# A change to a kernel

A Trainium2 kernel in Tile for eight cores. Each change is traced through the code before it is run; then its result is given, and at the end why.

## The inputs

From the reference program:

~~~python
kernel_name = 'mk_adaln_d1_jaxref_r4_ee35c0'
~~~

The reference program's inputs, by name, type and shape, before any split over the cores:

~~~text
L0_attn_x: bfloat16 [2, 2048, 256]
L0_attn_Wq: bfloat16 [256, 1024]
L0_attn_Wk: bfloat16 [256, 1024]
L0_attn_Wv: bfloat16 [256, 1024]
L0_attn_Wo: bfloat16 [1024, 256]
L0_ffn_g1: bfloat16 [256]
L0_ffn_g2: bfloat16 [256]
L0_ffn_Wq: bfloat16 [256, 256]
L0_ffn_Wkc: bfloat16 [64, 256]
L0_ffn_Wvc: bfloat16 [64, 256]
L0_ffn_Wo: bfloat16 [256, 256]
L0_ffn_Wr: bfloat16 [8, 256]
L0_ffn_expert_bias: bfloat16 [8]
L0_ffn_sW1: bfloat16 [256, 256]
L0_ffn_sW2: bfloat16 [256, 256]
L0_ffn_sW3: bfloat16 [256, 256]
L0_ffn_eW1: bfloat16 [8, 256, 256]
L0_ffn_eW2: bfloat16 [8, 256, 256]
L0_ffn_eW3: bfloat16 [8, 256, 256]
L0_c: bfloat16 [2, 256]
L0_wmod: bfloat16 [256, 1536]
~~~

## The kernel

This version passes the check below. Parts that the changes do not touch are left out, as marked.

~~~python
from contextlib import ExitStack
import numpy as np
import ml_dtypes
import concourse.bass as bass
import concourse.tile as tile
from concourse import mybir
from concourse.libnrt import PhysicalAddress, get_dma_mask_from_physical, logical_to_physical_core_id
from concourse.kernels.custom_comms.mesh import tile_mesh_allgather_device
DT = mybir.dt
F32, BF, F16 = DT.float32, DT.bfloat16, DT.float16
AF = mybir.ActivationFunctionType
ALU = mybir.AluOpType
AX = mybir.AxisListType
GROUPS = [list(range(8))]
SAME = all(
    logical_to_physical_core_id(lg, n, trn_type="TRN2") == logical_to_physical_core_id(lg, n + 2, trn_type="TRN2")
    for lg in range(128)
    for n in range(2)
)
ALL = ("core_a", "core_b", "hbm")
def input_shard_spec():
    return {
        "L0_c": ("core_a", None),
        "L0_ffn_eW1": (ALL, None, None),
        "L0_ffn_eW2": (ALL, None, None),
        "L0_ffn_eW3": (ALL, None, None),
    }
def _tables():
    key = np.arange(128)[:, None]
    qry = np.arange(64)[None, :]
    band = np.where((key >= qry) & (key <= qry + 64), 0.0, -1e30).astype(np.float32)
    bt = np.concatenate([band.T, band.T], 0)
    masks = np.tile(bt[None, :, None, :], (8, 1, 8, 1))
    for r in (0, 4):
        masks[r, :, 0, :64] = -1e30
    return masks.reshape(8 * 128, 1024).astype(ml_dtypes.bfloat16)
def kernel(tc, ins, outs):
    nc = tc.nc
    out = outs[0]
    PS = bass.MemoryType.PSUM
# ... lines 41 to 48 left out
    with ExitStack() as ctx:
        per = ctx.enter_context(tc.tile_pool(name="per", bufs=1))
        T = lambda name, shape, d: per.tile(shape, d, name=name)
# ... lines 52 to 111 left out
        wrT = T("wrT", [128, 2, 8], BF)
        g32 = T("g32", [128, 2, 2], F32)
        modB = T("modB", [128, 4, 256], F32)
        modC = T("modC", [128, 4], F32)
        x1 = T("x1", [128, 4, 256], F32)
        X = T("X", [128, 4, 256], F32)
# ... lines 118 to 123 left out
        npre = T("npre", [128, 8], F32)
        nc.gpsimd.tensor_tensor(npre[:, 0:1], nhalf[:, 0:1], nhalf[:, 0:1], ALU.mult)
        eye2 = T("eye2", [128, 64], BF)
        den1 = T("den1", [128, 8, 8], F32)
        ones = T("ones", [128, 1], F32)
        nc.vector.memset(ones[:], 1.0)
        FIVE = [mybir.EngineType.PE, mybir.EngineType.Activation, mybir.EngineType.DVE, mybir.EngineType.Pool, mybir.EngineType.SP]
        def in_range(den, n):
            tot = T(f"tot{n}", [128, 1], F32)
            cnt = T(f"cnt{n}", [1, 1], DT.int32)
            def local():
                ok = T(f"ok{n}", [128, n], F32)
                nc.vector.tensor_scalar(ok[:], den, 1e-25, None, ALU.is_ge)
                nc.vector.scalar_tensor_tensor(ok[:], den, 1e30, ok[:], ALU.is_le, ALU.mult)
                nc.vector.reduce_sum(tot[:], ok[:], axis=AX.X)
            def total(pf):
                nc.tensor.matmul(pf, tot[:], ones[:], start=True, stop=True)
                return lambda: nc.vector.tensor_scalar(cnt[:], pf, 128.0 * n - 0.5, None, ALU.is_le)
            return cnt, local, total
        def rsqrt(o, var, eps, w):
            n = var.shape[-1]
            l = w.tile([128, 8], F32, name="lnv")
            nc.vector.tensor_scalar_add(l[:, 0:n], var, eps)
            nc.gpsimd.tensor_tensor(o, l[:, 0:n], nhalf[:, 0:n], ALU.pow)
        kv_mine = T("kv_mine", [128, 1284], BF)
        kv_rest = T("kv_rest", [128, 3, 1284], BF)
        fence = T("fence", [128, 1], F32)
        nc.vector.memset(fence[:], 0.0)
        v16 = kv_mine[:, 1024:1284].bitcast(F16).rearrange("p (j d) -> p j d", d=65)
        def kv_exchange():
            with tc.collective(replica_groups=GROUPS, shared_outs=[kv_rest[:], fence[:]], sems=2) as cc:
                arrived, passed = cc.sems
                met = cc.remote_sem_update_broadcast(passed).ins
                for arm in tc.SwitchCoreId([mybir.EngineType.Pool], n=256 if SAME else 512):
                    rank = arm.logical % 8
                    mine = logical_to_physical_core_id(arm.logical, arm.node_id_4, trn_type="TRN2")
                    free = 0xFFFF
                    for d in (1, 2, 3):
                        mate = (rank // 4) * 4 + (rank + d) % 4
                        ph = logical_to_physical_core_id(arm.logical - rank + mate, arm.node_id_4, trn_type="TRN2")
                        ok = get_dma_mask_from_physical(mine, ph) & free
                        use = sum(1 << e for e in [e for e in range(16) if ok >> e & 1][:5])
                        assert bin(use).count("1") == 5
                        free &= ~use
                        pa = PhysicalAddress.from_phys(ph)
                        cc.remote_dma(
                            kv_rest[:, 3 - d, :], kv_mine[:], remote_sem=arrived, pid=pa.pnc, routing_id=pa.rid,
                            dma_engine_mask=use,
                        )
                cc.wait_inc(arrived, 15, acquire=[kv_rest[:]])
                cc.wait_inc(passed, met.remote_sem_inc(), acquire=[fence[:]])
        ENG = {mybir.EngineType.PE, mybir.EngineType.Activation, mybir.EngineType.DVE}
        with (
            tc.tile_pool(name="w1", bufs=2) as wk,
            tc.tile_pool(name="pA", bufs=1, space=PS) as pp,
            tc.tile_pool(name="a1", bufs=1) as a1,
            tc.manual_schedule(engines=ENG),
        ):
            two = lambda t: pp.tile([128, 2, 512], F32, name=t)
            one = lambda t: pp.tile([128, 512], F32, name=t)
            if True:
                warm = wk.tile([128, 1], F32, name="warm")
                nc.scalar.activation(warm[:], shift2[:], AF.Exp)
                st = wk.tile([128, 5, 6], F32, name="st")
                mv = wk.tile([128, 5, 2], F32, name="mv")
                nc.vector.memset(mv[:], 1.0)
                rs = wk.tile([128, 5], F32, name="rs")
                c32 = wk.tile([128, 2], F32, name="c32")
                s32 = wk.tile([128, 2], F32, name="s32")
                s3 = wk.tile([128, 2, 3], BF, name="s3")
                nc.vector.tensor_copy(c32[:], cT[:])
                nc.scalar.activation(s32[:], c32[:], AF.Exp, scale=-1.0)
                gate = [
                    lambda: nc.vector.tensor_scalar_add(s32[:], s32[:], 1.0),
                    lambda: nc.vector.reciprocal(s32[:], s32[:]),
                    lambda: nc.vector.tensor_mul(s32[:], s32[:], c32[:]),
                    lambda: nc.vector.tensor_copy(s3[:, :, 0], s32[:]),
                    lambda: nc.vector.tensor_sub(s32[:], s32[:], s3[:, :, 0]),
                    lambda: nc.vector.tensor_copy(s3[:, :, 1], s32[:]),
                    lambda: nc.vector.tensor_sub(s32[:], s32[:], s3[:, :, 1]),
                    lambda: nc.vector.tensor_copy(s3[:, :, 2], s32[:]),
                ]
                for j in (1, 2, 3, 4, 0):
# ... lines 207 to 218 left out
                sB = a1.tile([128, 2, 3, 128], BF, name="sB")
                nc.gpsimd.tensor_copy(sB[:], s3[:].unsqueeze(3).to_broadcast([128, 2, 3, 128]))
                pc = one("tr")
                for q in range(4):
                    for k in range(2):
                        nc.tensor.matmul(
                            pc[:, 4 * q : 4 * q + 3], wmod[:, k, q * 128 : q * 128 + 128], s3[:, k, :],
                            start=(k == 0), stop=(k == 1),
                        )
                xn = a1.tile([128, 5, 256], F32, name="xn")
                h32 = xn[:].rearrange("p a b -> p (a b)")[:, 0:1152].rearrange("p (k n) -> p k n", k=2)
                h_hi = a1.tile([128, 2, 576], BF, name="h_hi")
                h_lo = a1.tile([128, 2, 576], BF, name="h_lo")
                hp = [two("A"), two("B")]
                for j in (1, 2, 3, 4, 0):
                    n = 128 if j < 4 else 64
                    nc.vector.tensor_scalar(
                        xn[0:n, j, :], x_u[0:n, j, :], mv[0:n, j, 0:1], rs[0:n, j : j + 1], ALU.subtract, ALU.mult
                    )
                    for k in range(2):
# ... lines 239 to 243 left out
                for k in range(2):
                    flat = hp[k][:].rearrange("p a b -> p (a b)")[:, 0:576]
                    nc.scalar.activation(
                        h32[:, k, :], flat, AF.Identity, scale=modC[:, 2 + k : 3 + k], bias=modC[:, k : k + 1]
                    )
                    nc.vector.tensor_copy(h_hi[:, k, :], h32[:, k, :])
                    nc.vector.tensor_sub(h_lo[:, k, :], h32[:, k, :], h_hi[:, k, :])
                nc.gpsimd.memset(v16[:, :, 64:65], 1.0)
                v_hi = a1.tile([128, 5, 16, 65], BF, name="v_hi")
                v_lo = a1.tile([128, 5, 16, 64], BF, name="v_lo")
                vo_hi = a1.tile([128, 4, 16, 65], BF, name="vo_hi")
                vo_lo = a1.tile([128, 4, 16, 64], BF, name="vo_lo")
                nc.gpsimd.memset(v_hi[:, :, :, 64:65], 1.0)
                for j in range(5):
                    n = 128 if j < 4 else 64
# ... lines 259 to 271 left out
                for j in range(4):
# ... lines 273 to 275 left out
                    nc.sync.dma_start(out=vo_lo[64:128, j], in_=v_lo[0:64, j + 1])
                nc.gpsimd.tensor_copy(g32[:], g12[:])
                ew_mine = a1.tile([128, 3, 2, 256], BF, name="ew_mine")
                def transpose_w(dst, src):
                    pt = pp.tile([128, 2, 256], BF, name="tr")
                    for a in range(2):
                        for b in range(2):
                            nc.tensor.transpose(
                                pt[:, b, a * 128 : a * 128 + 128], src[:, a, b * 128 : b * 128 + 128], idb[:]
                            )
                    nc.vector.tensor_copy(dst, pt[:])
                def transpose_small():
                    pt = pp.tile([128, 2, 256], BF, name="tr")
                    for b in range(2):
                        nc.tensor.transpose(pt[:, b, 0:128], kvraw[:, b * 128 : b * 128 + 128], idb[:])
                        nc.tensor.transpose(pt[:, b, 128:136], wr_raw[:, b * 128 : b * 128 + 128], idb[0:8, 0:8])
                    nc.vector.tensor_copy(wkT[:, :, 0:64], pt[:, :, 0:64])
                    nc.vector.tensor_copy(wkT[:, :, 64:128], pt[:, :, 0:64])
                    nc.vector.tensor_copy(wvT[:], pt[:, :, 64:128])
                    nc.vector.tensor_copy(wrT[:], pt[:, :, 128:136])
                nc.gpsimd.tensor_copy(eye2[0:64, :], idb[0:64, 0:64])
                nc.gpsimd.tensor_copy(eye2[64:128, :], idb[64:128, 64:128])
                fill = [lambda m=m: transpose_w(ew_mine[:, m], eraw[:, m]) for m in range(3)]
                fill += [lambda m=m: transpose_w(swT[:, m], sraw[:, m]) for m in range(5)] + [transpose_small]
                Q, K, PT, OT = {}, {}, {}, {}
                def proj(p):
                    cs = slice(p * 128, p * 128 + 128)
                    pq = one("pq")
                    i = 0
# ... lines 305 to 318 left out
                    q_hi = wk.tile([128, 512], BF, name="q_hi")
                    q_lo = wk.tile([128, 512], BF, name="q_lo")
                    nc.scalar.copy(q_hi[:], pq[:])
                    nc.vector.tensor_sub(q_lo[:], pq[:], q_hi[:])
                    k_hi = wk.tile([128, 576], BF, name="k_hi")
                    k_lo = wk.tile([128, 576], BF, name="k_lo")
# ... lines 325 to 328 left out
                def scores(p):
                    (q_hi, q_lo), (k_hi, k_lo) = Q[p], K[p]
                    S = two("B")
                    for b in range(8):
                        bs = slice(b * 64, b * 64 + 64)
                        ks = slice(b * 64, b * 64 + 128)
                        for ti in range(4):
                            for a in range(2):
                                r = slice(64 * a, 64 * a + 64)
                                lhs, rhs = (
                                    (maskT[r, b, :], eye2[r, :]),
# ... lines 340 to 346 left out
                    P = wk.tile([128, 2, 512], F32, name="P")
                    nc.scalar.activation(P[:], S[:], AF.Exp, scale=0.125)
                    split_p(p, P)
                def split_p(p, P, n=512):
                    P_hi = P[:].rearrange("p a b -> p (a b)").bitcast(BF).rearrange("p (a b t) -> p a b t", a=2, t=2)[:, :, :, 1]
                    P_lo = wk.tile([128, 2, 512], BF, name="P_lo")
                    nc.gpsimd.tensor_sub(P_lo[:, :, 0:n], P[:, :, 0:n], P_hi[:, :, 0:n])
                    PT[p] = (P_hi, P_lo)
                def av(p):
                    P_hi, P_lo = PT[p]
                    O = two("C")
                    for a in range(2):
                        h = 2 * p + a
                        for b2 in range(4):
                            for ti in range(3):
                                for par in range(2):
                                    b = 2 * b2 + par
                                    vh = (vo_hi if par else v_hi)[:, b2, h, :]
                                    vl = (vo_lo if par else v_lo)[:, b2, h, :]
                                    r = slice(64 * par, 64 * par + 64)
                                    bs = slice(b * 64, b * 64 + 64)
                                    lhs, rhs = ((P_hi, vh), (P_hi, vl), (P_lo, vh))[ti]
                                    w = 64 if ti == 1 else 65
# ... lines 370 to 374 left out
                    rd = wk.tile([128, 2, 4, 1], F32, name="rd")
# ... lines 376 to 378 left out
                    o32 = wk.tile([128, 4, 2, 64], F32, name="o32")
# ... lines 380 to 384 left out
                def otr(p):
                    pt2 = one("tr")
                    for i in range(4):
                        nc.tensor.transpose(
                            pt2[:, i * 128 : i * 128 + 128], OT[p][:, i].rearrange("p a d -> p (a d)"), id32[:]
                        )
                    nc.scalar.copy(oT_hi[:, p, :], pt2[:])
                    nc.vector.tensor_sub(oT_lo[:, p, :], pt2[:], oT_hi[:, p, :])
                def exact_attention1():
# ... lines 394 to 400 left out
                    with tc.For_i(0, 2, 1) as w:
                        for dst, src in zip(hh, (h_hi, h_lo)):
                            nc.gpsimd.tensor_copy(dst, src[:, :, bass.ds(w * 256, 320)])
                        nc.gpsimd.tensor_copy(
                            mk.rearrange("p b n -> p (b n)"),
                            maskT[:].rearrange("p b n -> p (b n)")[:, bass.ds(w * 512, 512)],
                        )
                        with tc.For_i(0, 8, 1) as u:
                            for dst, src, d in ((ve_h, v_hi, 65), (ve_l, v_lo, 64), (vo_h, vo_hi, 65), (vo_l, vo_lo, 64)):
                                for j in range(2):
                                    nc.gpsimd.tensor_copy(
                                        dst[:, j].rearrange("p h d -> p (h d)"),
                                        flat(src[:])[:, bass.ds(w * (32 * d) + u * (2 * d) + j * 16 * d, 2 * d)],
# ... lines 414 to 422 left out
                            q_hi = wk.tile([128, 512], BF, name="q_hi")
                            q_lo = wk.tile([128, 512], BF, name="q_lo")
                            k_hi = wk.tile([128, 576], BF, name="k_hi")
                            k_lo = wk.tile([128, 576], BF, name="k_lo")
# ... lines 427 to 429 left out
                            S = two("B")[:, 0, :].rearrange("p (b n) -> p b n", b=4)
                            for b in range(4):
                                bs, ks = slice(b * 64, b * 64 + 64), slice(b * 64, b * 64 + 128)
                                for ti in range(4):
                                    for a in range(2):
                                        r = slice(64 * a, 64 * a + 64)
                                        lhs, rhs = (
                                            (eye2[r, :], mk[r, b, :]),
# ... lines 438 to 444 left out
                            nm = wk.tile([128, 4], F32, name="nm")
                            nc.vector.reduce_max(nm[:], S, axis=AX.X)
                            nc.vector.tensor_scalar(nm[:], nm[:], -0.125, None, ALU.mult)
                            E = wk.tile([128, 2, 512], F32, name="P")[:, 0, :].rearrange("p (b n) -> p b n", b=4)
                            tp = two("C")[:, 0, :].rearrange("p (b n) -> p b n", b=4)
                            for b in range(4):
                                nc.scalar.activation(E[:, b], S[:, b], AF.Exp, scale=0.125, bias=nm[:, b : b + 1])
                                nc.tensor.transpose(tp[:, b], E[:, b], id32[:])
                            P = wk.tile([128, 2, 512], F32, name="P")
# ... lines 454 to 459 left out
                            O = two("A")
                            for a in range(2):
                                for b2 in range(2):
                                    for ti in range(3):
                                        for par in range(2):
                                            vh = (vo_h if par else ve_h)[:, b2, a, :]
                                            vl = (vo_l if par else ve_l)[:, b2, a, :]
                                            r = slice(64 * par, 64 * par + 64)
                                            bs = slice((2 * b2 + par) * 64, (2 * b2 + par) * 64 + 64)
                                            lhs, rhs = ((P_hi, vh), (P_hi, vl), (P_lo, vh))[ti]
                                            nc.tensor.matmul(
# ... lines 471 to 474 left out
                            rd = wk.tile([128, 2, 4, 1], F32, name="rd")
                            nc.vector.reciprocal(rd[:, :, 0:2], Ov[:, :, :, 64:65])
                            o32 = wk.tile([128, 4, 2, 64], F32, name="o32")
# ... lines 478 to 489 left out
                def modulation_rows():
# ... lines 491 to 503 left out
                    for s in (0, 3):
                        sg = wk.tile([128, 256], F32, name="sg")
                        nc.vector.tensor_scalar(sg[:], modB[:, s, :], 0.0, 2.0, ALU.is_ge, ALU.mult)
                        nc.scalar.activation(modB[:, s, :], modB[:, s, :], AF.Abs)
                        nc.vector.tensor_scalar(modB[:, s, :], modB[:, s, :], 0.25, None, ALU.max)
                        nc.vector.scalar_tensor_tensor(
                            modB[:, s, :], sg[:], -1.0, modB[:, s, :], ALU.add, ALU.mult
                        )
                Wo_px = {}
                def wo(p):
                    if p == 0:
                        Wo_px[0] = two("A")
                    for i in range(4):
                        for t, oo in enumerate((oT_hi, oT_lo)):
                            nc.tensor.matmul(
                                Wo_px[0][:, i // 2, (i % 2) * 256 : (i % 2) * 256 + 256],
                                oo[:, p, i * 128 : i * 128 + 128], aWo[:, p, :],
                                start=(p == 0 and t == 0 and i % 2 == 0), stop=(p == 7 and t == 1),
                                skip_group_check=True,
                            )
# ... lines 524 to 544 left out
            if True:
                mv2 = a1.tile([128, 4, 2], F32, name="mv2")
                st2 = a1.tile([128, 4, 6], F32, name="st2")
                ms = a1.tile([128, 4], F32, name="ms")
                rs2 = a1.tile([128, 4], F32, name="rs2")
                rs3 = a1.tile([128, 4], F32, name="rs3")
                n_hi = a1.tile([128, 2, 512], BF, name="n_hi")
                n_lo = a1.tile([128, 2, 512], BF, name="n_lo")
                xr = [xn[:, i, :] for i in range(4)]
                np_ = []
                def ln_a(i):
                    px = Wo_px[0][:, i // 2, (i % 2) * 256 : (i % 2) * 256 + 256]
                    nc.vector.tensor_mul(x1[:, i, :], px, modB[:, 0, :])
                    nc.gpsimd.tensor_add(x1[:, i, :], x1[:, i, :], x_t[:, i, :])
                def ln_a2(i):
                    nc.vector.bn_stats(st2[:, i, :], x1[:, i, :])
                    nc.vector.bn_aggr(mv2[:, i, :], st2[:, i, :])
                    rsqrt(rs2[:, i : i + 1], mv2[:, i, 1:2], 1e-5, wk)
                def ln_b(i):
                    t = wk.tile([128, 256], F32, name="lt")
                    nc.vector.scalar_tensor_tensor(
                        t[:], x1[:, i, :], mv2[:, i, 0:1], modB[:, 2, :], ALU.subtract, ALU.mult
                    )
                    nc.vector.scalar_tensor_tensor(
                        X[:, i, :], t[:], rs2[:, i : i + 1], modB[:, 1, :], ALU.mult, ALU.add
                    )
                    junk = wk.tile([128, 256], F32, name="junk")
                    nc.scalar.activation(
                        junk[:], X[:, i, :], AF.Square, scale=1.0 / 16.0, accum_out=ms[:, i : i + 1]
                    )
                def ln_c(i):
                    rsqrt(rs3[:, i : i + 1], ms[:, i : i + 1], 1e-6, wk)
                def ln_d(i):
                    nc.scalar.activation(xr[i], X[:, i, :], AF.Copy, scale=rs3[:, i : i + 1])
                    for k in range(2):
                        nc.tensor.transpose(
                            np_[k][:, i * 128 : i * 128 + 128], xr[i][:, k * 128 : k * 128 + 128], id32[:]
                        )
                def proj2(dst, w, cols):
                    i = 0
                    for hh in (n_hi, n_lo):
                        for k in range(2):
                            nc.tensor.matmul(dst, w[:, k, cols], hh[:, k, :], start=(i == 0), stop=(i == 3))
                            i += 1
                bad1, local1, total1 = in_range(den1[:].rearrange("p a b -> p (a b)"), 64)
                def to_n():
                    np_[:] = [one("pq"), one("tr")]
                    wo(5)
                    wo(6)
                    otr(7)
                    wo(7)
                    for i in range(9):
                        for d, step in enumerate((ln_a, ln_a2, ln_b, ln_c, ln_d)):
                            if 0 <= i - d < 4:
                                step(i - d)
                        if i == 5:
                            local1()
                        if i == 6:
                            last1 = total1(two("B")[0:1, 0, 0:1])
                        if i == 7:
                            last1()
                    for k in range(2):
                        nc.scalar.activation(n_hi[:, k, :], np_[k][:], AF.Copy, scale=g32[:, 0, k : k + 1])
                        nc.vector.scalar_tensor_tensor(
                            n_lo[:, k, :], np_[k][:], g32[:, 0, k : k + 1], n_hi[:, k, :], ALU.mult, ALU.subtract
                        )
                def to_kv():
                    pk2 = one("pq")
                    proj2(pk2[:], wkT, slice(0, 128))
                    pv2 = two("C")
                    for j in range(4):
                        i = 0
                        for hh in (n_hi, n_lo):
                            for k in range(2):
                                nc.tensor.matmul(
                                    pv2[:, 0, j * 64 : j * 64 + 64], hh[:, k, j * 128 : j * 128 + 128], wvT[:, k, :],
                                    start=(i == 0), stop=(i == 3),
                                )
                                i += 1
                    for c0, c1 in ((0, 128), (128, 512)):
                        nc.scalar.copy(kv_mine[:, c0:c1], pk2[:, c0:c1])
                        nc.vector.tensor_sub(kv_mine[:, 512 + c0 : 512 + c1], pk2[:, c0:c1], kv_mine[:, c0:c1])
                    nc.scalar.copy(v16[:, :, 0:64], pv2[:, 0, 0:256].rearrange("p (j d) -> p j d", d=64))
                def exact_ln():
                    oof = [t[:].rearrange("p a n -> p (a n)") for t in (oT_hi, oT_lo)]
                    x1f, Xf, xtf = (t[:].rearrange("p i d -> p (i d)") for t in (x1, X, x_t))
                    with tc.For_i(0, 4, 1) as i:
                        cs, ts = bass.ds(i * 256, 256), bass.ds(i * 128, 128)
                        px = two("C")
                        n = 0
                        for p in range(8):
                            for oo in oof:
                                nc.tensor.matmul(
                                    px[:, 0, 0:256], oo[:, bass.ds(i * 128 + p * 512, 128)], aWo[:, p, :],
                                    start=(n == 0), stop=(n == 15),
                                )
                                n += 1
                        xs = wk.tile([128, 256], F32, name="lt")
                        nc.vector.tensor_mul(xs[:], px[:, 0, 0:256], modB[:, 0, :])
                        nc.vector.tensor_add(xs[:], xs[:], xtf[:, cs])
                        nc.gpsimd.tensor_copy(x1f[:, cs], xs[:])
                        nc.vector.bn_stats(st2[:, 0, :], xs[:])
                        nc.vector.bn_aggr(mv2[:, 0, :], st2[:, 0, :])
                        rsqrt(rs2[:, 0:1], mv2[:, 0, 1:2], 1e-5, wk)
                        nc.vector.scalar_tensor_tensor(
                            xs[:], xs[:], mv2[:, 0, 0:1], modB[:, 2, :], ALU.subtract, ALU.mult
                        )
                        nc.vector.scalar_tensor_tensor(
                            xs[:], xs[:], rs2[:, 0:1], modB[:, 1, :], ALU.mult, ALU.add
                        )
                        nc.gpsimd.tensor_copy(Xf[:, cs], xs[:])
                        junk = wk.tile([128, 256], F32, name="junk")
                        nc.scalar.activation(junk[:], xs[:], AF.Square, scale=1.0 / 16.0, accum_out=ms[:, 0:1])
                        rsqrt(rs3[:, 0:1], ms[:, 0:1], 1e-6, wk)
                        nc.vector.tensor_scalar(xs[:], xs[:], rs3[:, 0:1], None, ALU.mult)
                        pn = one("tr")
                        for k in range(2):
                            nc.tensor.transpose(pn[:, k * 128 : k * 128 + 128], xs[:, k * 128 : k * 128 + 128], id32[:])
                        for k in range(2):
                            pk_, gk = pn[:, k * 128 : k * 128 + 128], g32[:, 0, k : k + 1]
                            nc.scalar.activation(n_hi[:, k, ts], pk_, AF.Copy, scale=gk)
                            nc.vector.scalar_tensor_tensor(
                                n_lo[:, k, ts], pk_, gk, n_hi[:, k, ts], ALU.mult, ALU.subtract
                            )
                to_n()
                redo1 = nc.values_load(bad1[0:1, 0:1], engines=FIVE, min_val=0, max_val=1)
                with tc.If(redo1 > 0):
                    exact_attention1()
                    exact_ln()
                q2_hi = T("q2_hi", [128, 2, 512], BF)
                q2_lo = T("q2_lo", [128, 2, 512], BF)
                for m in range(2):
                    pq2 = two("AB"[m])
                    proj2(pq2[:, 0, :], swT[:, 3], slice(m * 128, m * 128 + 128))
                    nc.scalar.copy(q2_hi[:, m, :], pq2[:, 0, :])
                    nc.vector.tensor_sub(q2_lo[:, m, :], pq2[:, 0, :], q2_hi[:, m, :])
                to_kv()
                kv_exchange()
        late = ctx.enter_context(tc.tile_pool(name="late", bufs=1))
        L_ = lambda name, shape, d: late.tile(shape, d, name=name)
        o2 = L_("o2", [128, 2, 4, 128], F16)
        X2 = L_("X2", [128, 4, 256], F32)
        R = L_("R", [128, 4, 256], F32)
        xfT = L_("xfT", [128, 2, 512], F16)
        xfl = L_("xfl", [128, 2, 512], F16)
        combT = L_("combT", [8, 512], BF)
        id16 = L_("id16", [128, 128], F16)
        efull = L_("efull", [128, 16], F32)
        nc.gpsimd.tensor_copy(id16[:], idb[:])
        nc.gpsimd.memset(efull[:], float(np.e))
        res = [L_(f"res{h}", [128, 512], BF) for h in range(2)]
        gat = [L_(f"gat{h}", [128, 8, 512], BF) for h in range(2)]
        den2 = L_("den2", [128, 2, 8], F32)
        def to_first(h):
            with tc.collective(replica_groups=GROUPS, shared_outs=[gat[h][:], fence[:]], sems=2) as cc:
                arrived, passed = cc.sems
                met = cc.remote_sem_update_broadcast(passed).ins
                for arm in tc.SwitchCoreId([mybir.EngineType.Pool], n=256 if SAME else 512):
                    phys = lambda r: logical_to_physical_core_id(
                        arm.logical - arm.logical % 8 + r, arm.node_id_4, trn_type="TRN2"
                    )
                    masks = [get_dma_mask_from_physical(phys(r), phys(0)) for r in range(8)]
                    rank = arm.logical % 8
                    pa = PhysicalAddress.from_phys(phys(0))
                    cc.remote_dma(
                        gat[h][:, rank, :], res[h][:], remote_sem=arrived, pid=pa.pnc, routing_id=pa.rid,
                        dma_engine_mask=masks[rank],
                    )
                    if rank == 0:
                        cc.wait_inc(arrived, sum(bin(m).count("1") for m in masks), acquire=[gat[h][:]])
                cc.wait_inc(passed, met.remote_sem_inc(), acquire=[fence[:]])
        KV = [kv_mine[:, :]] + [kv_rest[:, d, :] for d in range(3)]
        of = out.rearrange("b s d -> (b s) d").rearrange("(r i p) d -> p r i d", i=4, p=128)
        with (
            tc.tile_pool(name="w2", bufs=4) as wk,
            tc.tile_pool(name="wg", bufs=1) as wg,
            tc.tile_pool(name="pg", bufs=2, space=PS) as pg,
        ):
            gl = lambda shape, d: pg.tile(shape, d, name="gl")
            def glue(h):
                hs = slice(h * 256, h * 256 + 256)
                hi = slice(2 * h, 2 * h + 2)
                g = {}
                t = lambda name, shape, d=F32: wg.tile(shape, d, name=name)
                def s0():
                    pt = gl([128, 2, 2, 128], F16)
                    for i in range(2):
                        for k in range(2):
                            nc.tensor.transpose(pt[:, i, k, :], o2[:, k, 2 * h + i, :], id16[:])
                    g["oT"] = t("oT", [128, 2, 2, 128], F16)
                    nc.vector.tensor_copy(g["oT"][:], pt[:])
                def s1():
                    px = gl([128, 2, 256], F32)
                    for i in range(2):
# ... lines 739 to 744 left out
                    for i in range(2):
                        junk = t("junk", [128, 256])
                        nc.scalar.activation(
                            junk[:], X2[:, 2 * h + i, :], AF.Square, scale=1.0 / 16.0, accum_out=ms[:, i : i + 1]
                        )
                    nc.gpsimd.tensor_mul(R[:, hi, :], X2[:, hi, :], modB[:, 3:4, :].to_broadcast([128, 2, 256]))
                    nc.gpsimd.tensor_add(R[:, hi, :], R[:, hi, :], x1[:, hi, :])
                    g["ms"] = ms
                def s1b():
                    g["rs"] = t("rs", [128, 2])
                    rsqrt(g["rs"][:], g["ms"][:], 1e-6, wg)
                def s1c():
                    xr = t("xr", [128, 2, 256])
                    for i in range(2):
                        nc.vector.tensor_scalar(
                            xr[:, i, :], X2[:, 2 * h + i, :], g["rs"][:, i : i + 1], None, ALU.mult
                        )
                    g["xr"] = xr
                def s2():
                    pn = gl([128, 2, 256], F32)
                    for i in range(2):
# ... lines 766 to 769 left out
                    for k in range(2):
                        gk = g32[:, 1, k : k + 1]
                        nc.vector.tensor_scalar(xfT[:, k, hs], pn[:, k, :], gk, None, ALU.mult)
                        nc.vector.scalar_tensor_tensor(
                            xfl[:, k, hs], pn[:, k, :], gk, xfT[:, k, hs], ALU.mult, ALU.subtract
                        )
                def s3():
# ... lines 777 to 786 left out
                    L = t("L", [128, 2, 8])
# ... lines 788 to 791 left out
                    Le = t("Le", [128, 2, 8])
                    nc.gpsimd.tensor_tensor(
                        Le[:], efull[:].rearrange("p (a b) -> p a b", a=2), L[:], ALU.pow
                    )
                    g["L"] = Le
                def s3b():
                    L = g["L"]
# ... lines 799 to 804 left out
                        nc.vector.max(t8[:, i, :], L[:, i, :])
                    dw = t("dw", [128, 2, 1])
                    nc.vector.tensor_sub(dw[:], t8[:, :, 0:1], t8[:, :, 1:2])
                    w2_ = t("w2_", [128, 2, 1])
                    nc.gpsimd.tensor_tensor(w2_[:], efull[:, 0:2].unsqueeze(2), dw[:], ALU.pow)
                    g["t8"], g["w2"], g["dw"] = t8, w2_, dw
                def s3c():
                    L, t8, w2_, dw = g["L"], g["t8"], g["w2"], g["dw"]
                    bc = lambda v: v.to_broadcast([128, 2, 8])
                    comb = t("comb", [128, 2, 8])
                    nc.vector.tensor_scalar_add(w2_[:], w2_[:], 1.0)
                    nc.vector.reciprocal(w2_[:], w2_[:])
                    nc.vector.tensor_scalar(dw[:], w2_[:], -2.0, 1.0, ALU.mult, ALU.add)
                    nc.vector.tensor_tensor(comb[:], L[:], bc(t8[:, :, 0:1]), ALU.is_equal)
                    nc.vector.tensor_mul(comb[:], comb[:], bc(dw[:]))
                    nc.vector.tensor_add(comb[:], comb[:], bc(w2_[:]))
                    nc.vector.tensor_tensor(L[:], L[:], bc(t8[:, :, 1:2]), ALU.is_ge)
                    nc.vector.tensor_mul(comb[:], comb[:], L[:])
                    g["comb"] = comb
                def s4():
                    pct = gl([8, 256], F32)
                    for i in range(2):
                        nc.tensor.transpose(pct[:, i * 128 : i * 128 + 128], g["comb"][:, i, :], id32[:])
                    nc.vector.tensor_copy(combT[:, hs], pct[:])
                return dict(s0=s0, s1=s1, s1b=s1b, s1c=s1c, s2=s2, s3=s3, s3b=s3b, s3c=s3c, s4=s4)
            G0, G1 = glue(0), glue(1)
            with (
                tc.tile_pool(name="ps2", bufs=2, space=PS) as pb,
                tc.tile_pool(name="po2", bufs=1, space=PS) as po,
                tc.manual_schedule(engines=ENG),
            ):
                plan0 = {2: ("s0",), 4: ("s1",), 6: ("s1b", "s1c"), 8: ("s2",), 10: ("s3",), 12: ("s3b",), 14: ("s3c",), 16: ("s4",)}
                for h in range(2):
                    hs = slice(h * 256, h * 256 + 256)
                    O2 = po.tile([128, 2, 512], F32, name="O2")
                    Ps = {}
                    def sc2(kt):
                        src = KV[kt // 4]
                        kc = (kt % 4) * 128
                        S = pb.tile([128, 2, 2, 256], F32, name="S2")
                        for m in range(2):
                            for ti, (ko, qq) in enumerate(((0, q2_hi), (0, q2_lo), (512, q2_hi))):
                                for a in range(2):
                                    r = slice(64 * a, 64 * a + 64)
                                    nc.tensor.matmul(
                                        S[:, a, m, :], src[r, ko + kc : ko + kc + 128], qq[r, m, hs],
                                        start=(ti == 0), stop=(ti == 2),
                                    )
                        P = wk.tile([128, 2, 2, 256], BF, name="P2")
                        nc.scalar.activation(P[:], S[:], AF.Exp, scale=0.125, bias=shift2[:, 0:1])
                        Ps[kt] = P
                    def av2(kt):
                        P = Ps[kt]
                        vv = KV[kt // 4][:, 1024:1284].bitcast(F16)[:, (kt % 4) * 65 : (kt % 4) * 65 + 65]
                        for a in range(2):
                            for m in range(2):
                                for i in range(2):
                                    n = 2 * m + i
                                    nc.tensor.matmul(
                                        O2[:, a, n * 65 : n * 65 + 65], P[:, a, m, i * 128 : i * 128 + 128], vv,
                                        start=(kt == 0 and n == 0), stop=(kt == 15), skip_group_check=True,
                                    )
                    for kt in range(0, 18, 2):
                        for j in (kt, kt + 1):
                            if j < 16:
                                sc2(j)
                        for j in (kt - 2, kt - 1):
                            if j >= 0:
                                av2(j)
                        if h == 1:
                            for name in plan0.get(kt, ()):
                                G0[name]()
                        elif kt in (6, 10):
                            nc.vector.memset(gat[kt == 10][:], 0.0)
                    Ov = O2[:, :, 0:260].rearrange("p a (m i d) -> p a m i d", i=2, d=65)
                    rd = wk.tile([128, 2, 2, 2], F32, name="rd2")
                    nc.vector.reciprocal(rd[:], Ov[:, :, :, :, 64])
                    nc.vector.tensor_copy(den2[:, h].rearrange("p (a m i) -> p a m i", a=2, m=2), Ov[:, :, :, :, 64])
                    o2v = o2[:, :, 2 * h : 2 * h + 2, :].rearrange("p m i (a d) -> p a m i d", a=2)
                    for a in range(2):
                        for m in range(2):
                            nc.vector.tensor_mul(
                                o2v[:, a, m], Ov[:, a, m, :, 0:64], rd[:, a, m].unsqueeze(2).to_broadcast([128, 2, 64])
                            )
            with (
                tc.tile_pool(name="ph", bufs=2, space=PS) as ph,
                tc.tile_pool(name="py", bufs=2, space=PS) as py,
                tc.manual_schedule(engines=ENG),
            ):
                order = [8] + list(range(8))
                gs, cbs = {}, {}
                Ys = [py.tile([128, 2, 256], F32, name="Y") for _ in range(2)]
                def weights(e):
                    if e == 8:
                        return swT[:, 0], swT[:, 1], swT[:, 2]
                    v = ewT[:, e, :].rearrange("p (m k n) -> p m k n", m=3, k=2)
                    return v[:, 0], v[:, 1], v[:, 2]
                def combine(h, e):
                    cb = gl([128, 2, 256], F32)
                    for j in range(2):
                        nc.tensor.matmul(
                            cb[:, j, :], selr[:, e + j, :], combT[:, h * 256 : h * 256 + 256], start=True, stop=True
                        )
                    if (h, e) not in cbs:
                        cbs[h, e] = cbs[h, e + 1] = wk.tile([128, 2, 256], BF, name="cbs")
                    nc.scalar.copy(cbs[h, e][:], cb[:])
                def hidden(h, e, W=None):
                    W1, W3 = W or weights(e)[0:2]
                    hh = ph.tile([128, 2, 2, 256], F32, name="hh")
# ... lines 914 to 920 left out
                    sl = wk.tile([128, 2, 256], BF, name="sl")
# ... lines 922 to 924 left out
                    if (h, e) not in gs:
                        gs[h, e] = wk.tile([128, 2, 256], BF, name="gg")
                    nc.vector.tensor_mul(gs[h, e][:], hh[:, 1], sl[:])
                def down(h, e):
                    W2 = weights(e)[2]
                    gg = gs[h, e]
                    for i in range(2):
                        for k in range(2):
                            nc.tensor.matmul(
                                Ys[h][:, i, :], gg[:, k, i * 128 : i * 128 + 128], W2[:, k, :],
                                start=(e == 8 and k == 0 and i == 0), stop=(e == 7 and k == 1),
                                skip_group_check=True,
                            )
                def finish(h):
                    ff = wk.tile([128, 2, 256], F32, name="ff")
                    rv = res[h][:].rearrange("p (i d) -> p i d", d=256)
                    nc.vector.tensor_mul(ff[:], Ys[h][:], modB[:, 3:4, :].to_broadcast([128, 2, 256]))
                    nc.vector.tensor_add(rv, ff[:], R[:, 2 * h : 2 * h + 2, :])
                def send(h):
                    to_first(h)
                    for r in range(8):
                        nc.sync.dma_start(
                            out=of[:, r, 2 * h : 2 * h + 2],
                            in_=gat[h][:, r, :].rearrange("p (i d) -> p i d", d=256),
                        )
                def experts(h, n):
                    if n < 9:
                        hidden(h, order[n])
                    if n % 2 == 0 and n < 8:
                        combine(h, n)
                    if n:
                        down(h, order[n - 1])
                def exact_attention2():
                    o2f = o2[:].rearrange("p m i d -> p (m i d)")
                    qz = wg.tile([128, 2, 8, 2, 128], BF, name="eqz")
                    nc.vector.memset(qz[:], 0.0)
                    for a in range(2):
                        r = slice(64 * a, 64 * a + 64)
                        for z, t in enumerate((q2_hi, q2_lo)):
                            nc.vector.tensor_copy(
# ... lines 965 to 967 left out
                    with tc.For_i(0, 16, 1) as c:
                        SS = [ph.tile([128, 2, 2, 256], F32, name="hh") for _ in range(2)]
                        mx = wg.tile([128, 2], F32, name="emx")
# ... lines 971 to 981 left out
                        nm = wg.tile([128, 1], F32, name="enm")
                        nc.vector.tensor_max(nm[:], mx[:, 0:1], mx[:, 1:2])
                        nc.vector.tensor_scalar(nm[:], nm[:], -0.125, None, ALU.mult)
                        P = wg.tile([128, 2, 1024], BF, name="eP")
                        PT_ = wg.tile([128, 16, 128], BF, name="ePT")
                        for z in range(2):
                            nc.scalar.activation(
                                P[:, z, :], SS[z][:].rearrange("p a b c -> p (a b c)"), AF.Exp, scale=0.125,
                                bias=nm[:, 0:1],
                            )
# ... lines 992 to 995 left out
                        O = gl([128, 65], F32)
                        for kt in range(16):
                            vv = KV[kt // 4][:, 1024:1284].bitcast(F16)[:, (kt % 4) * 65 : (kt % 4) * 65 + 65]
                            nc.tensor.matmul(O[:], PT_[:, kt, :], vv, start=(kt == 0), stop=(kt == 15))
                        rd = wg.tile([128, 1], F32, name="erd")
                        nc.vector.reciprocal(rd[:], O[:, 64:65])
                        nc.vector.tensor_scalar(
                            o2f[:, bass.ds(c * 64, 64)], O[:, 0:64], rd[:, 0:1], None, ALU.mult
                        )
                bad2, local2, total2 = in_range(den2[:].rearrange("p a b -> p (a b)"), 16)
                plan1 = {0: ("s0",), 1: ("s1",), 2: ("s1b",), 3: ("s1c", "s2"), 4: ("s3",), 6: ("s3b",), 7: ("s3c",), 8: ("s4",)}
                for n in range(10):
                    experts(0, n)
# ... lines 1009 to 1017 left out
                with tc.If(redo2 > 0):
# ... lines 1019 to 1028 left out
                    with tc.For_i(0, 8, 1) as e:
# ... lines 1030 to 1036 left out
                        cbs[0, 0] = wk.tile([128, 2, 256], BF, name="cbs")
                        nc.scalar.copy(cbs[0, 0][:, 0, :], cb[:])
                        w1 = [wg.tile([128, 2, 256], BF, name=f"ew{m}") for m in range(2)]
                        for m in range(2):
                            for k in range(2):
                                nc.gpsimd.tensor_copy(w1[m][:, k, :], part(m)[k])
                        hidden(0, 0, (w1[0], w1[1]))
                        gg, W2 = gs[0, 0], part(2)
# ... lines 1045 to 1059 left out
~~~

## The check

Each version is built for the chip and then run in the instruction-level simulator with its race detector on. The run must end, and the outputs must be finite and agree with the reference within bounds. A version can fail by a data race, a semaphore race, a deadlock, NaN or inf, wrong values, a read of memory that it has not written, or a refusal by the build. The simulator fills memory that was never written with NaN and refuses most reads of bytes that still belong to an earlier tile. Tile gives a tile its slot at its first write; tiles of one tag take their slots in the order in which the code first writes them, while other ready work may be reordered; a deadlock over slots is found when the kernel is built.

## Change 1, to the kernel above

~~~diff
--- before.py
+++ after.py
@@ -587,6 +587,14 @@
                             nc.tensor.matmul(dst, w[:, k, cols], hh[:, k, :], start=(i == 0), stop=(i == 3))
                             i += 1
                 bad1, local1, total1 = in_range(den1[:].rearrange("p a b -> p (a b)"), 64)
+                def ln_e(h):
+                    c = slice(h * 256, h * 256 + 256)
+                    for k in range(2):
+                        gk = g32[:, 0, k : k + 1]
+                        nc.scalar.activation(n_hi[:, k, c], np_[k][:, c], AF.Copy, scale=gk)
+                        nc.vector.scalar_tensor_tensor(
+                            n_lo[:, k, c], np_[k][:, c], gk, n_hi[:, k, c], ALU.mult, ALU.subtract
+                        )
                 def to_n():
                     np_[:] = [one("pq"), one("tr")]
                     wo(5)
@@ -597,17 +605,15 @@
                         for d, step in enumerate((ln_a, ln_a2, ln_b, ln_c, ln_d)):
                             if 0 <= i - d < 4:
                                 step(i - d)
+                        if i == 7:
+                            ln_e(0)
                         if i == 5:
                             local1()
                         if i == 6:
                             last1 = total1(two("B")[0:1, 0, 0:1])
                         if i == 7:
                             last1()
-                    for k in range(2):
-                        nc.scalar.activation(n_hi[:, k, :], np_[k][:], AF.Copy, scale=g32[:, 0, k : k + 1])
-                        nc.vector.scalar_tensor_tensor(
-                            n_lo[:, k, :], np_[k][:], g32[:, 0, k : k + 1], n_hi[:, k, :], ALU.mult, ALU.subtract
-                        )
+                    ln_e(1)
                 def to_kv():
                     pk2 = one("pq")
                     proj2(pk2[:], wkT, slice(0, 128))
@@ -671,6 +677,8 @@
                 with tc.If(redo1 > 0):
                     exact_attention1()
                     exact_ln()
+                to_kv()
+                kv_exchange()
                 q2_hi = T("q2_hi", [128, 2, 512], BF)
                 q2_lo = T("q2_lo", [128, 2, 512], BF)
                 for m in range(2):
@@ -678,8 +686,6 @@
                     proj2(pq2[:, 0, :], swT[:, 3], slice(m * 128, m * 128 + 128))
                     nc.scalar.copy(q2_hi[:, m, :], pq2[:, 0, :])
                     nc.vector.tensor_sub(q2_lo[:, m, :], pq2[:, 0, :], q2_hi[:, m, :])
-                to_kv()
-                kv_exchange()
         late = ctx.enter_context(tc.tile_pool(name="late", bufs=1))
         L_ = lambda name, shape, d: late.tile(shape, d, name=name)
         o2 = L_("o2", [128, 2, 4, 128], F16)
@@ -695,6 +701,8 @@
         res = [L_(f"res{h}", [128, 512], BF) for h in range(2)]
         gat = [L_(f"gat{h}", [128, 8, 512], BF) for h in range(2)]
         den2 = L_("den2", [128, 2, 8], F32)
+        for h in range(2):
+            nc.gpsimd.memset(gat[h][:], 0.0)
         def to_first(h):
             with tc.collective(replica_groups=GROUPS, shared_outs=[gat[h][:], fence[:]], sems=2) as cc:
                 arrived, passed = cc.sems
@@ -833,7 +841,7 @@
                 tc.tile_pool(name="po2", bufs=1, space=PS) as po,
                 tc.manual_schedule(engines=ENG),
             ):
-                plan0 = {2: ("s0",), 4: ("s1",), 6: ("s1b", "s1c"), 8: ("s2",), 10: ("s3",), 12: ("s3b",), 14: ("s3c",), 16: ("s4",)}
+                plan0 = {0: ("s0",), 2: ("s1",), 4: ("s1b", "s1c"), 6: ("s2",), 8: ("s3",), 12: ("s3b",), 14: ("s3c",), 16: ("s4",)}
                 for h in range(2):
                     hs = slice(h * 256, h * 256 + 256)
                     O2 = po.tile([128, 2, 512], F32, name="O2")
@@ -874,8 +882,6 @@
                         if h == 1:
                             for name in plan0.get(kt, ()):
                                 G0[name]()
-                        elif kt in (6, 10):
-                            nc.vector.memset(gat[kt == 10][:], 0.0)
                     Ov = O2[:, :, 0:260].rearrange("p a (m i d) -> p a m i d", i=2, d=65)
                     rd = wk.tile([128, 2, 2, 2], F32, name="rd2")
                     nc.vector.reciprocal(rd[:], Ov[:, :, :, :, 64])
~~~

### Trace

1. Hunks, in the diff's order.
 - New `ln_e(h)`: ACT writes `n_hi[:, k, c]` and DVE writes `n_lo[:, k, c]` for 256 columns, both from `np_[k]` (tags "pq", "tr") and `g32`.
 - `to_n`: `ln_e(0)` at `i == 7`, `ln_e(1)` after the loop, in place of the 512-column loop.
 - `to_kv()` and `kv_exchange()` move ahead of the `q2_hi`/`q2_lo` loop (tags "pq", "C" now before "A", "B"; sems `arrived`, `passed`).
 - `gat[0]`, `gat[1]` are zeroed by gpsimd after their `L_` calls; the DVE memsets at h = 0, kt 6 and 10 go.
 - `plan0`: s0 to s3 each come one slot (two kt) earlier; s3b, s3c, s4 stay.

2. `ln_e(0)`: are its columns written? The step at distance 4 is `ln_d(i - 4)`, so i=4 runs `ln_d(0)`, i=5 `ln_d(1)`, i=6 `ln_d(2)`, i=7 `ln_d(3)`; i=8 has no step left in 0..3. The inner `for d, step` loop finishes before `if i == 7: ln_e(0)`. Slice 0:256 needs tokens 0 and 1, transposed at i=4 and i=5. Slice 256:512 needs tokens 2 and 3, from i=6 and i=7. All 512 columns of both k are in code order before even the first `ln_e`.

3. PSUM bank conflict in `ln_e`? `np_[0]` and `np_[1]` are each [128, 512] F32, 2 KiB, one bank. ACT and DVE both read that bank, and the Trainium skill's PSUM page says even two reads by different engines collide. Tile serialises two engines in one bank within a tensor, and DVE also needs `n_hi[:, k, c]`, which ACT writes, so DVE follows ACT for each slice. The next ACT read of the same bank in `ln_e(1)` is held by the same bank tracking. PE's last writes, those of `ln_d(3)`, are tracked on the same tiles.

4. Operands: the DVE instruction has one PSUM tensor input (`np_`), the second tensor `n_hi` is in SBUF, and `gk` is a [128,1] pointer scalar. Outputs are SBUF BF. `g32` is written by `nc.gpsimd.tensor_copy(g32[:], g12[:])` well before. The name `np_` is resolved at call time, after `np_[:] = [one("pq"), one("tr")]`. Shapes agree at [128, 256].

5. Neighbours on DVE and ACT: at i=7 `ln_e(0)` now comes before `last1()`. `last1` reads the "B" tile that `total1` wrote by matmul at i=6; nothing in `ln_e` waits on `last1`, nor the reverse. `bad1` is still written before `values_load`. No cycle.

6. `to_kv` ahead of q2. `pk2 = one("pq")` reuses the slot of `np_[0]`, whose last reads on the main path are `ln_e(1)`, before it in code. Under the If, `exact_ln` uses "C" and "tr", also earlier. `pv2 = two("C")` follows earlier "C" users. The q2 loop takes "A" (after `Wo_px[0]`, last read by `ln_a(3)`, or the If's `O`) and "B" (after the tile that `last1` reads, or the If's `S`). The two groups share no tag, so swapping them changes no order of first writes within a tag. PSUM is A 2 + B 2 + C 2 + pq 1 + tr 1 = 8 banks, unchanged.

7. Does the exchange now block q2, or q2 block it? `kv_exchange` runs its switch on `[mybir.EngineType.Pool]`, and its sends read `kv_mine`, written by ACT and DVE in `to_kv` and by gpsimd for the ones column. The q2 work is PE, ACT and DVE, and reads `n_hi`, `n_lo`, `swT`; it needs no Pool result of the exchange. A peer's send waits for that peer's `to_kv` and for the group's ready signals, none of which waits on a send of this exchange, so no ring of waits arises. `arrived` still gets 3 sends × 5 engines = 15, matching `wait_inc(arrived, 15, ...)`. Nothing after it rewrites `kv_mine`.

8. `q2_hi` and `q2_lo` come from `per`, first written by `nc.scalar.copy` and the DVE subtraction for m=0 and m=1, before `sc2` reads them.

9. `gat` memset on gpsimd. Each tile is 8×512×2 = 8 KiB per partition, in SBUF, legal for GpSimd. Does it overwrite bytes that `a1`/`w1` tiles still use? `late` opens after those pools close; a tile gets its slot at its first write, and Tile makes that write wait on the release of the earlier tile, which depends on all its accessors. Those accessors are PE, ACT, DVE, DMA or earlier Pool work, none of which waits on `gat`.

10. Could a peer's remote write land in rank 0's `gat` before its memset? `to_first(h)` names `gat[h][:]` in `shared_outs`, and Tile tracks the memset as an earlier write to that tile, so this core's readiness follows it, whichever engine wrote it. The memset is still before `send(h)` in code. On other ranks the `of` stores read zeros from it, so removing the `elif` leaves no unwritten byte: both h are covered by `for h in range(2)`. The `fence` is untouched. Peak space: both `gat` tiles already coexisted with `w2` and `wg` from kt=10 of h=0 on.

11. `plan0` at h=1, kt=0: `sc2(0)`, `sc2(1)`, no `av2` (j = -2, -1), then `s0`. It transposes `o2[:, k, 0 + i, :]`. The writers are the four `tensor_mul(o2v[:, a, m], ...)` at the end of h=0, covering `2*h : 2*h+2` = 0:2 with all a, m. These are earlier in code and need only `av2(15)` of h=0, which is earlier on PE. PE waits for DVE, and DVE waits for nothing later on PE. `O2` for h=1 is first written at kt=2 in `av2(0)`, after the same reads.

12. Rest of the plan: kt=2 `s1` reads `g["oT"]`, copied at kt=0; kt=4 `s1b` reads `ms` from `s1`, then `s1c` reads `rs`; kt=6 `s2` reads `xr`; kt=8 `s3` reads `xfT`, `xfl`; kt=12 `s3b` reads `g["L"]`; 14 and 16 as before. Every key is even, within 0..16, and each stage runs exactly once. The "gl" order is pt, px, pn, then those of s3 and s4, unchanged, with 2 slots; banks are S2 4 + O2 2 + gl 2 = 8. Lines inside s1, s2, s3 and s3b are partly left out; their stage order is unchanged.

13. Pool neighbours: `rsqrt` in `s1b` puts a pow on Pool that DVE then waits for in `s1c`. Pool's earlier work is the exchange wait, the `gat` memsets and R's two operations, none depending on later DVE work. `id16`, read by `s0`, is written by gpsimd before. Pool and DVE may contend for the shared port, which costs time only.

14. Weighing: no fault was found. The riskiest new access is the `gat` memset, in memory that is reused and later written remotely; it is closed by the slot release and by `shared_outs=[gat[h][:], fence[:]]`. Next is `s0` at kt=0, closed by the `o2v` multiplications that precede it. The forecast is that the version passes.

Verdict before the run: it passes the check (chance of passing: 89 in 100).

### Result

The version passed the check.

## Why change 1 passed

A near version read memory that it had not written, or went out of bounds:

~~~text
concourse.bass_interp.WorkerFailure: Worker process crashed during simulation: 4 (exit code 1), 5 (exit code 1), 6 (exit code 1), 7 (exit code 1), 8 (exit code 1)
Worker 4 raised RuntimeError: Attempt to read data for sbuf tensor gat0_2866 (id: 182) accessed memory that's potentially conflicting with
- P_lo_1362 (line 352, id: 119)
(The other workers' errors are in this exception's `raised`, and on stderr.)
~~~

From that version to this one:

~~~diff
--- before.py
+++ after.py
@@ -702,4 +702,6 @@
         gat = [L_(f"gat{h}", [128, 8, 512], BF) for h in range(2)]
         den2 = L_("den2", [128, 2, 8], F32)
+        for h in range(2):
+            nc.gpsimd.memset(gat[h][:], 0.0)
         def to_first(h):
             with tc.collective(replica_groups=GROUPS, shared_outs=[gat[h][:], fence[:]], sems=2) as cc:
~~~

The place that could most easily have broken is `gat`. The change removes `nc.vector.memset(gat[kt == 10][:], 0.0)`. `to_first` sends every core's result into rank 0's `gat` only, yet `send(h)` on each core runs `nc.sync.dma_start` with `in_=gat[h][:, r, :]`. On the other ranks the only local write of `gat` that the printed lines show is the memset.

The line that keeps it right is `nc.gpsimd.memset(gat[h][:], 0.0)` inside `for h in range(2)`, placed after the `L_` calls. It covers both tiles in full, before the collective and before the stores.

The near version differs by exactly those two lines. Its workers 4 to 8 crashed; worker 4 reported that a read of `gat0_2866` met memory "potentially conflicting with" `P_lo_1362`, a `wk` tile of the closed `w1` pool. The bytes were reused, and without a write the read still found the earlier owner. Likely the read is the store of `gat[0]`; the message names the tensor, not the instruction.

The rule comes from the check and the message: bytes belong to the earlier tile until the new tile writes them. The moved exchange and the split `ln_e` keep their producers ahead of their readers.

On a chip. No chip run of this version is shown, and a pass in the simulator leaves that open.

The trace in hindsight. The forecast was right. Step 10 decided it: "removing the `elif` leaves no unwritten byte", because the loop covers both h and the other ranks' stores read those zeros. Step 9 named the reused memory, which the near version's message confirms with a `w1` tile under `gat`. Step 9's ordering against old accessors is Tile's tracking, and the run raised no race. Recounts hold: 8×512×2 = 8 KiB, 15 arrivals, 8 PSUM banks in each of the two phases. Step 12 rested in part on left-out lines of s1, s2, s3 and s3b, and said so for the stages' insides. The pass settles, in the simulator only, the doubts over `s0` at kt=0 and over the earlier `kv_exchange`. One step has a false item: step 13 counts the exchange wait among Pool's earlier work, but `cc.wait_inc`, as called here, executes nothing and holds no engine; it makes this core's later accesses of the `acquire=` buffers wait for the count. The step's conclusion stands without it.

To carry over. When a change removes or moves the fill of a buffer that a collective writes on one core only but every core later reads, check that a full local write still precedes the read on the other cores, above all where the buffer takes bytes of a closed pool.
